# A change to a kernel

A Trainium2 kernel in raw Bass. Each change is traced through the code before it is run; then its result is given, and at the end why.

## The inputs

From the reference program:

~~~python
kernel_name = 'mk_adaln_ffn_d2_seqx_r8_230b3b'
~~~

The reference program's inputs, by name, type and shape:

~~~text
x: float32 [8, 256, 128]
itok_B_0_2: int32 [8]
itok_B_0_8: int32 [8]
L0_cond_W1: float32 [128, 32]
L0_cond_b1: float32 [32]
L0_cond_v: float32 [32]
L0_ffn_gate_weight: float32 [8, 128]
L0_ffn_w1: float32 [8, 512, 128]
L0_ffn_b1: float32 [8, 512]
L0_ffn_w2: float32 [8, 128, 512]
L0_ffn_b2: float32 [8, 128]
L1_cond_W1: float32 [10, 128, 32]
L1_cond_b1: float32 [10, 32]
L1_cond_W2: float32 [10, 32, 128]
L1_cond_b2: float32 [10, 128]
L1_cond_gamma: float32 [10, 128]
L1_cond_beta: float32 [10, 128]
L1_ffn_gate_w: float32 [128, 8]
L1_ffn_w1: float32 [8, 128, 512]
L1_ffn_b1: float32 [8, 512]
L1_ffn_w2: float32 [8, 512, 128]
L1_ffn_b2: float32 [8, 128]
L1_ffn_gamma: float32 [128]
L1_ffn_beta: float32 [128]
~~~

## The kernel

This version passes the check below. Parts that the changes do not touch are left out, as marked.

~~~python
import numpy as np
import concourse.bass as bass
from concourse import mybir
from contextlib import ExitStack
F32 = mybir.dt.float32
F32R = mybir.dt.float32r
BF16 = mybir.dt.bfloat16
F16 = mybir.dt.float16
I32 = mybir.dt.int32
U32 = mybir.dt.uint32
ACT = mybir.ActivationFunctionType
ALU = mybir.AluOpType
# ... lines 13 to 28 left out
WS, XS, HS = 64.0, 16.0, 8.0
XP = 256.0
NR = 8
FULL = [(0, 2), (0, 2)]
AT = {
# ... lines 34 to 78 left out
    "raw": 2.6,
# ... lines 80 to 113 left out
def build_adaln_ffn(nc, t, out):
# ... lines 115 to 131 left out
    with ExitStack() as ctx:
        def sb(name, shape, dt=F32):
            return ctx.enter_context(nc.sbuf_tensor(name, shape, dt))
        def sem(name):
            return ctx.enter_context(nc.semaphore(name))
# ... lines 137 to 197 left out
        xbl = sb("xbl", [128, 512], F16)
        ident16 = sb("ident16", [128, 128], F16)
        h16 = sb("h16", [128, NH, 512], F16)
        l16 = sb("l16", [128, NH, 512], F16)
        scx = nc.dram_tensor("sorted_in", [E * CAP + TS, 2 * D], F16, kind="Internal").ap()
        scy = nc.dram_tensor("sorted_out", [NTL * TS, D], F32, kind="Internal").ap()
        xs = sb("xs", [128, TA, 2 * D], F16)
        n2f = sb("n2f", [128, 4 * D])
        off16 = sb("off16", [128, E], BF16)
        OH = sb("OH", [128, 2, TA, E])
        OB = sb("OB", [128, TA, E], BF16)
        wA = sb("wA", [128, TA, 2])
        triu = sb("triu", [128, 128], BF16)
        oh2 = sb("oh2", [128, 2, 4, E])
        region = sb("region", [128, E])
        zer = sb("zer", [128, ZC * D])
        e8 = sb("e8", [128, 4, E])
        ci = sb("ci", [128, E], I32)
        idx = sb("idx", [128, 2, TA], U32)
        pk2 = sb("pk2", [128, 2, TA])
        idx2 = sb("idx2", [128, 2, TA], U32)
        it256 = sb("it256", [128, NTL])
        cmp_ = sb("cmp_", [128, NTL, E])
        cmp2 = sb("cmp2", [128, NTL, E])
        tef = sb("tef", [128, 2, NTL])
        tei = sb("tei", [128, 3, NTL], I32)
        wraw = sb("wraw", [128, 2, 1024])
        wr = wraw[:, :, :].rearrange("p a n -> p (a n)")
        xr = wr.bitcast(F16)[:, 0:NX * 512].rearrange("p (k z d) -> p k z d", k=NX, z=2)
        xt = sb("xt", [128, NX, 2 * TS], F16)
        yo = sb("yo", [128, NY, 2 * D])
        mo1 = sb("mo1", [128, 2, D])
        mo = sb("mo", [128, 2, D])
        whl = sb("whl", [128, 2 * E * 512], F16)
        wh = whl[:, 0:E * 512].rearrange("p (e n) -> p e n", e=E)
        wl = whl[:, E * 512:2 * E * 512].rearrange("p (e n) -> p e n", e=E)
        w2 = sb("w2", [128, E, 512])
        w2s = w2[:, :, :].rearrange("p e n -> p (e n)").bitcast(F16).rearrange("p (e n) -> p e n", e=E)
        yg = whl[:, :].bitcast(F32)[:, 0:2 * TA * D].rearrange("p (k d) -> p k d", d=D)
        h32 = sb("h32", [128, NH, 512])
        tmp = sb("tmp", [128, NTMP, 512])
        cw1 = sb("cw1", [D, B, A])
        cb1 = sb("cb1", [A, B])
        cw2 = sb("cw2", [128, B, D])
        fgc = sb("fgc", [D, 2])
        hTs = sb("hTs", [128, 512])
        st = sb("st", [128, 4, 6])
        mv = sb("mv", [128, 2, 4, 2])
        rs = sb("rs", [128, 2, 4])
        mhalf = sb("mhalf", [128, 4])
        n1 = sb("n1", [128, 4 * D])
        x2 = sb("x2", [128, 4 * D])
        xn32 = sb("xn32", [128, 512])
        lg = sb("lg", [128, 4, E])
        dd = sb("dd", [128, 4])
        ee = sb("ee", [128, 4])
        base = sb("base", [128, 4])
        wk = sb("wk", [128, 4, 2])
        wo = sb("wo", [128, 2, 4, E])
        c4 = sb("c4", [128, 4, 5])
        mx8 = sb("mx8", [128, 4, 8])
        ix8 = sb("ix8", [128, 4, 8], U32)
        iota8 = sb("iota8", [128, 4, E])
        oh = sb("oh", [128, 2, 4, E])
        cw = sb("cw", [128, 4, E])
        cwT = sb("cwT", [32, 128])
        bank = [ctx.enter_context(nc.psum_tensor(f"bank{i}", [128, 512], F32)) for i in range(8)]
        ld = {}
        def load_sem(name):
            ld[name] = sem("ld_" + name)
            return ld[name]
        s_m1 = sem("s_m1")
        s_g = sem("s_g")
        s_hia = sem("s_hia")
        s_hid = sem("s_hid")
        s_lo = sem("s_lo")
        s_m2 = sem("s_m2")
        s_ysv = sem("s_ysv")
        s_tmp = sem("s_tmp")
        s_tma = sem("s_tma")
# ... lines 278 to 283 stand in the diff
        s_w16 = sem("s_w16")
        s_w2b = [sem(f"s_w2b{e}") for e in range(E)]
        s_w2f = sem("s_w2f")
        t_rk = sem("t_rk")
        t_ix = sem("t_ix")
        t_pl = sem("t_pl")
        t_te = sem("t_te")
        t_z = sem("t_z")
        t_zm = sem("t_zm")
        t_sc = sem("t_sc")
        t_xr = [sem(f"t_xr{i}") for i in range(NX)]
        t_tr = sem("t_tr")
        t_xl = sem("t_xl")
        t_yo = sem("t_yo")
        t_ys = [sem(f"t_ys{i}") for i in range(NY)]
        t_yg = [sem(f"t_yg{i}") for i in range(TA)]
        t_mo1 = sem("t_mo1")
        t_mo = sem("t_mo")
        t_moe = sem("t_moe")
        t_b2 = sem("t_b2")
        s_ab = sem("s_ab")
        s_raw = [sem(f"s_raw{i}") for i in range(2)]
        s_G = [sem(f"s_G{i}") for i in range(NGS)]
        s_scr = sem("s_scr0")
        s_scr1 = [sem(f"s_scr1_{g}") for g in range(NG)]
        s_gtb = [sem(f"s_gtb{i}") for i in range(GA)]
        s_out = sem("s_out")
        p_at = sem("p_at")
        p_th = sem("p_th")
        p_sc = sem("p_sc")
        p_v = sem("p_v")
        p_m = sem("p_m")
        p_col = sem("p_col")
        p_pm = sem("p_pm")
        p_ex = sem("p_ex")
        p_po = sem("p_po")
        p_no = sem("p_no")
        p_tr = sem("p_tr")
        p_ev = sem("p_ev")
        p_lg = sem("p_lg")
        p_x = sem("p_x")
        p_row = sem("p_row")
        p_off = sem("p_off")
        p_lc = sem("p_lc")
        p_one = sem("p_one")
        b_cnt = sem("b_cnt")
        b_sum = sem("b_sum")
        b_upd = sem("b_upd")
        b_g = sem("b_g")
        b_gt = sem("b_gt")
        b_ev = sem("b_ev")
        m_h = sem("m_h")
        m_hs = sem("m_hs")
        m_xa = sem("m_xa")
        m_mv = sem("m_mv")
        m_rs = sem("m_rs")
        m_n1 = sem("m_n1")
        m_xh = sem("m_xh")
        m_xs = sem("m_xs")
        m_oh = sem("m_oh")
        m_x2 = sem("m_x2")
        m_mv2 = sem("m_mv2")
        m_rs2 = sem("m_rs2")
        m_n2 = sem("m_n2")
        m_x2T = sem("m_x2T")
        m_nT = sem("m_nT")
        m_u1 = sem("m_u1")
        m_nb = sem("m_nb")
        m_xn = sem("m_xn")
        m_sp = sem("m_sp")
        m_lg = sem("m_lg")
        m_d = sem("m_d")
        m_e = sem("m_e")
        m_dd = sem("m_dd")
        m_cw = sem("m_cw")
        m_cT = sem("m_cT")
        m_cE = sem("m_cE")
        m_one = sem("m_one")
        chain = {"dve": [sem("c_dve"), 0], "pool": [sem("c_pool"), 0], "act": [sem("c_act"), 0]}
        def link(eng, who, ins):
# ... lines 364 to 368 left out
        def at(q, pos, fn):
            Q[q].append((pos, len(Q[q]), fn))
# ... lines 371 to 405 left out
        def after(name, g):
            return PLACE[g].get(name, AT.get(name))
        terms = []
        kept = sorted(range(ND), key=lambda s: (STEPS[s][2], s))
        for s in range(NS0 + E):
            if s >= ND:
                terms.append((unit0(s) + 4 + LAG + AT["term"], "y", s))
            else:
                terms.append((4 * ND + AT["kept0"] + KEPT * kept.index(s), "y", s))
# ... lines 415 to 437 left out
        EX = [-40.0, -39.0, -38.0, -37.0, -36.0, -35.0, -34.0, -33.0]
# ... lines 439 to 472 left out
        for pos, key, free in misc:
            i = 0 if held[0][0] <= held[1][0] else 1
            mb[key] = (6 + i, held[i][1])
            held[i] = (pos + HOLD.get(key[0], 0.8), free)
# ... lines 477 to 548 left out
        def pe_m2(u):
# ... lines 550 to 552 left out
            def fn(pe):
# ... lines 554 to 580 left out
                if not SPLIT[u]:
                    j = FULL[layer].index(c)
# ... lines 583 to 585 left out
                if layer == 0:
                    j = 2 * NF + SPL0.index(c)
# ... lines 588 to 597 left out
        def act_gelu(u):
            kind, v, c = UNITS[u]
            def fn(act):
# ... lines 601 to 605 left out
                if kind == "tile":
                    for k in range(2):
                        last = act.activation(bank[u % 4][:, k * TS:k * TS + TS], bank[u % 4][:, k * TS:k * TS + TS],
                                              ACT.Gelu, bias=b1f[1][:, 2 * c + k:2 * c + k + 4 * (E - 1) + 1][:, bass.ds(r, 1)],
                                              scale=1.0 / (WS * XS))
# ... lines 611 to 614 left out
                act.activation(o, bank[u % 4][:, :],
                               ACT.Gelu if layer else ACT.Gelu_apprx_tanh,
                               bias=b1f[layer][:, e * 4 + c:e * 4 + c + 1],
                               scale=1.0 / (WS * XS) if layer else 1.0 / (WS * XP)).then_inc(s_g, 1)
            return fn
        def hi_part(q, u):
            def fn(eng):
# ... lines 622 to 626 left out
                else:
                    eng.tensor_scalar(dst, bank[u % 4][:, :], HS, None, ALU.mult).then_inc(s_hid, 1)
            return fn
        def lo_part(u):
            def fn(dve):
# ... lines 632 to 636 left out
                dve.scalar_tensor_tensor(l16[:, slot(u), :], bank[u % 4][:, :], HS, h16[:, slot(u), :],
                                         ALU.mult, ALU.subtract).then_inc(s_lo, 1)
# ... lines 639 to 657 left out
        def gated(i, v):
            def fn(dve):
# ... lines 660 to 672 left out
                dve.scalar_tensor_tensor(o, src, b2T[layer][:, e:e + 1], Gs[:, j % NGS, :], ALU.add, ALU.mult)\
# ... lines 674 to 689 left out
                    eng.wait_ge(m_xa, v + 1)
                a = acc[:, g * 512:g * 512 + 512]
                eng.tensor_tensor(a, a, tmp[:, i % NTMP, :], ALU.add).then_inc(s_acc, 1)
            return fn
        def add_moe(i, g):
            def fn(dve):
                dve.wait_ge(t_moe, 4 * g + 4)
                dve.wait_ge(s_ab, g + 1)
                dve.wait_ge(s_acc, i)
                a = acc[:, g * 512:g * 512 + 512]
                dve.tensor_tensor(a, a, bank[mb[("moe", g)][0]][:, :], ALU.add).then_inc(s_acc, 1)
            return fn
        def add_b2(g):
            def fn(dve):
                dve.wait_ge(t_b2, g + 1)
                dve.wait_ge(s_acc, max(done0[g], where[("x2", g)] + 1))
                a = acc[:, g * 512:g * 512 + 512]
                dve.tensor_tensor(a, a, bank[mb[("b2", g)][0]][:, :], ALU.add).then_inc(s_ab, 1)
            return fn
        for g in range(GA):
            at("dve", BP[g] + 0.02, add_b2(g))
        for i, (pos, kind, v) in enumerate(terms):
            if kind == "y":
                at("dve", pos, gated(i, v))
            elif kind == "x2":
                at("act", pos + AT["copied"], copied(i, kind, v))
            else:
                at("dve", pos + 0.05, add_moe(i, v))
                continue
            if i + 1 in done0.values() or (kind == "y" and v >= NS0):
                at("dve", pos + 0.05, add(i, kind, v))
            else:
                at("pool", pos + AT["add"], add(i, kind, v))
        def load_gates(j):
            ti = ys[j]
            s = terms[ti][2]
            layer, e, g, _ = STEPS[s]
            def fn(sp):
                if layer == 0:
                    sp.wait_ge(s_scr, 16)
                else:
                    sp.wait_ge(s_scr1[g], 16)
                if j >= NGS:
                    sp.wait_ge(*in_tmp(ys[j - NGS]))
                src = scr[layer][4 * g:4 * g + 4, e:e + 1, :].rearrange("t e p -> e t p")
                sp.dma_start(Gs[:, j % NGS, :].rearrange("q (t p) -> q t p", t=4),
                             src.to_broadcast([128, 4, 128])).then_inc(s_G[j % NGS], 16)
            return fn
        for j, ti in enumerate(ys):
            s = terms[ti][2]
            pos = terms[ys[j - NGS]][0] + 1.5 if j >= NGS else PG + 2
            if STEPS[s][0] == 1:
                jj = [i for i in ys if STEPS[terms[i][2]][0] == 1].index(ti)
                pos = max(pos, US + 36.2 + 2 * jj if jj < 3 else US + 42.2 + 0.1 * jj)
            at("sp", pos, load_gates(j))
        ORDER16 = [5, 6, 7, 0, 1, 2, 3, 4]
        NL = E
        def w_free(k):
            return -50.0 + 2 * k if k < 4 else -20.0 + 6.0 * (k - 4)
        P16 = 4 * ND + 6 + KEPT * ND + 2.0
        def w_pos(k):
            if k < NL:
                return w_free(k)
            return P16 + W16 * (k - NL)
        def loaded(k):
            return 16 * (k // 2 + 1)
        def raw_read(eng, k):
            if k < NL:
                eng.wait_ge(s_w, k + 1)
                eng.wait_ge(s_wv, k + 1)
            else:
                eng.wait_ge(s_w16, k - NL + 1)
        def load_w(k):
            def fn(sp):
                if k >= 2:
                    raw_read(sp, k - 2)
                src = t["w_0"][:, k, :] if k < NL else t["w_1"][:, ORDER16[k - NL], :]
                sp.dma_start(wraw[:, k % 2, :], src).then_inc(s_raw[k % 2], 16)
            return fn
        def scale_w(k):
# ... lines 770 to 780 stand in the diff
        def high_w(k):
            raw = wraw[:, k % 2, :]
            w2r, w2h, _ = w2_parts(k)
            def by_act(act):
                act.wait_ge(s_ws, k + 1)
# ... lines 786 to 792 stand in the diff
        def low_w(k):
            raw = wraw[:, k % 2, :]
            w2r, w2h, w2l = w2_parts(k)
            def fn(pool):
                pool.wait_ge(s_wh, k + 1)
                pool.tensor_tensor(wl[:, k, :], raw[:, 0:512], wh[:, k, :], ALU.subtract).then_inc(s_w, 1)
                if NF:
                    pool.tensor_scalar(w2[:, k, 0:NF * 128], raw[:, 512:512 + NF * 128], HS, None, ALU.mult)
                pool.tensor_tensor(w2l, w2r, w2h, ALU.subtract).then_inc(s_wv, 1)
            return fn
        last_kept = max(where[("y", s)] for s in range(ND))
        def w16_high(k):
            e = ORDER16[k - NL]
            def fn(act):
                act.wait_ge(s_raw[k % 2], loaded(k))
                act.wait_ge(*in_tmp(last_kept))
                act.activation(w16[:, e * 2048:e * 2048 + 1024], wraw[:, k % 2, :], ACT.Copy, scale=WS).then_inc(s_w16h, 1)
            return fn
        def w16_low(k):
            e = ORDER16[k - NL]
            def fn(dve):
                dve.wait_ge(s_w16h, k - NL + 1)
                dve.scalar_tensor_tensor(w16[:, e * 2048 + 1024:e * 2048 + 2048], wraw[:, k % 2, :], WS,
                                         w16[:, e * 2048:e * 2048 + 1024], ALU.mult, ALU.subtract).then_inc(s_w16, 1)
# ... lines 817 to 823 stand in the diff
                at("act", w_pos(k) + AT["w16h"], w16_high(k))
                at("dve", w_pos(k) + AT["w16l"], w16_low(k))
            if k:
                at("sp", -60.0 + k if k < 2 else w_pos(k - 2) + AT["raw"], load_w(k))
        def load_w2b(e):
            def fn(sp):
                if e == 0:
                    sp.wait_ge(s_m2, US)
                raw = t["w_1"][:, e, 512:1024].rearrange("p (c n) -> p c n", c=4)[:, FULL[1][0]:4:2, :]
                sp.dma_start(w2[:, e, 0:256].rearrange("p (c n) -> p c n", c=2), raw).then_inc(s_w2b[e], 16)
            return fn
        def scale_w2b(e):
            def fn(pool):
                pool.wait_ge(s_w2b[e], 16)
                pool.tensor_scalar(w2[:, e, 0:256], w2[:, e, 0:256], WS * HS, None, ALU.mult).then_inc(s_w2f, 1)
            return fn
        for e in range(E):
            at("sp", US + 8.2 + 2.0 * e, load_w2b(e))
            at("pool", US + 14.2 + 2.0 * e, scale_w2b(e))
        for name in ("c0", "c1", "ids", "xtm", "bitc", "ident", "ty", "sel", "identb", "g0"):
            load_sem(name)
        for g in range(NG):
            load_sem(f"x{g}")
        load_sem("mask")
        def load_x(eng, g):
            eng.dma_start(acc[:, g * 512:g * 512 + 512], t["xT"][:, g * 512:g * 512 + 512]).then_inc(ld[f"x{g}"], 16)
        def sp_loads(sp):
            sp.dma_start(w1c[:, :], t["w1c"]).then_inc(ld["c0"], 16)
            load_x(sp, 0)
            load_x(sp, 1)
            sp.wait_ge(ld["x0"], 16)
            sp.dma_start(maskt[:, :, :], t["maskt"].rearrange("k p c -> p k c")).then_inc(ld["mask"], 16)
            load_w(0)(sp)
            sp.dma_start(xtm[:, :, 0:D], t["xtm"]).then_inc(ld["xtm"], 16)
        def pool_loads(pool):
            pool.wait_ge(t_zm, 1)
            pool.dma_start(selr[0:B, :], t["sel"]).then_inc(ld["sel"], 16)
        def sp_loads2(sp):
            sp.dma_start(bitc[:, :], t["bitc"]).then_inc(ld["bitc"], 16)
        def act_loads(act):
            act.dma_start(ids[:, :], t["ids"].rearrange("(a n) -> a n", a=1)).then_inc(ld["ids"], 16)
            act.dma_start(cst[:, :], t["cst"]).then_inc(ld["c1"], 16)
            act.dma_start(ty[:, :], t["ids"][0:B].rearrange("(n a) -> n a", a=1)).then_inc(ld["ty"], 16)
            load_x(act, 2)
            load_x(act, 3)
            act.dma_start(ident[:, :], t["ident"]).then_inc(ld["ident"], 16)
            act.dma_start(identb[:, :], t["identb"]).then_inc(ld["identb"], 16)
            act.dma_start(gw0[:, :], t["gw0"]).then_inc(ld["g0"], 16)
            act.dma_start(b1f[0][:, :], t["b1_0"]).then_inc(ld["g0"], 16)
        at("sp", -100, sp_loads)
        at("sp", -57.5, sp_loads2)
        at("act", -101, act_loads)
        for name in ("bias", "gw1", "fgc", "iota8", "sort", "lang"):
            load_sem(name)
        def sp_consts(sp):
            for i in range(2):
                sp.dma_start(b2T[i][:, :], t[f"b2T_{i}"]).then_inc(ld["bias"], 16)
            sp.dma_start(b2f[:, :], t["b2_1"]).then_inc(ld["bias"], 16)
            sp.dma_start(b1f[1][:, :], t["b1_1"]).then_inc(ld["bias"], 16)
            sp.dma_start(gw1[:, :], t["gw1"]).then_inc(ld["gw1"], 16)
            sp.dma_start(fgc[:, :], t["fgc"]).then_inc(ld["fgc"], 16)
            sp.dma_start(iota8[:, :, :], t["iota8"]).then_inc(ld["iota8"], 16)
            sp.dma_start(triu[:, :], t["triu"]).then_inc(ld["sort"], 16)
            sp.dma_start(it256[:, :], t["it256"]).then_inc(ld["sort"], 16)
            sp.dma_start(region[:, :], t["region"]).then_inc(ld["sort"], 16)
            sp.dma_start(off16[:, :], t["off16"]).then_inc(ld["sort"], 16)
        zr = scx.rearrange("(n p c) d -> n p (c d)", p=128, c=ZC)
        def sp_zero(i):
            def fn(sp):
                if i == 0:
                    sp.wait_ge(t_zm, 3)
                sp.dma_start(zr[i, :, :], zer[:, :].bitcast(F16)).then_inc(t_z, 16)
            return fn
        def sp_lang(b):
            def fn(sp):
                if b == 0:
                    sp.wait_ge(m_one, 3)
                r = sp.value_load(lid[0:1, b:b + 1], min_val=0, max_val=LANGS - 1)
                sp.dma_start(cw1[:, b, :], t["cw1"][bass.ds(r, 1), :, :].rearrange("a p c -> p (a c)")).then_inc(ld["lang"], 16)
                sp.dma_start(cb1[:, b:b + 1], t["cb1"][bass.ds(r, 1), :].rearrange("a p -> p a")).then_inc(ld["lang"], 16)
# ... lines 904 to 911 left out
        def behind(k):
            return w_pos(k - 2) + AT["raw"] + 0.1
# ... lines 914 to 1013 left out
        def norm(b):
            def fn(dve):
# ... lines 1016 to 1021 left out
                ln(dve.tensor_tensor(rr[:, b % 2, 0, :], pb[:, D:512:256],
                                     maskt[:, mask_kind(dve, "dve", b), 512:514].rearrange("p a n -> p (a n)"), ALU.mult))
                ln(dve.reciprocal(rr[:, b % 2, 1, :], rr[:, b % 2, 0, :]))
                for j in range(2):
                    last = dve.tensor_scalar(ptm[:, b % 2, j * 128:j * 128 + 128], pb[:, j * 256:j * 256 + D],
                                             rr[:, b % 2, 1, j:j + 1], None, ALU.mult)
                last.then_inc(p_no, 1)
            return fn
        def xsplit(b):
            def fn(dve):
# ... lines 1032 to 1034 left out
                link(dve, "dve", dve.tensor_scalar(o_h, pT[:, b % 2, :], XP, None, ALU.mult))
                dve.scalar_tensor_tensor(o_l, pT[:, b % 2, :], XP, o_h, ALU.mult, ALU.subtract).then_inc(p_x, 1)
# ... lines 1037 to 1043 left out
        for b in range(B):
# ... lines 1045 to 1048 left out
            at("act", p + PD[2] if b > 1 else EX[4 + b] + 0.5, evac(b))
# ... lines 1050 to 1073 left out
        for b in range(B):
            at("pe", EX[b], exponent(b))
            at("act", EX[b] + 0.45, act_exponent(b))
        at("act", -100, act_prologue)
        def dve_prologue(dve):
# ... lines 1079 to 1083 left out
            dve.tensor_scalar(vz[:, :], vm[:, :], vc[:, 0:1], None, ALU.mult).then_inc(p_v, 1)
# ... lines 1085 to 1087 left out
            for k in range(3):
                last = dve.tensor_scalar(off_t[:, k:k + 1], ty[:, :], float(k), -BIG, ALU.is_equal, ALU.mult)
# ... lines 1090 to 1132 left out
        def bis_update(r):
            def fn(dve):
# ... lines 1135 to 1138 left out
                if r == 0:
                    ln(dve.tensor_scalar(bis[:, 0:1], o[:, 0:1], float(T_POS), None, ALU.is_lt))
                    ln(dve.tensor_scalar(bis[:, 1:2], bis[:, 0:1], -2.0, 1.0, ALU.mult, ALU.add))
                    ln(dve.tensor_scalar(bis[:, 2:3], bis[:, 0:1], float(KTH - T_POS), float(T_POS), ALU.mult, ALU.add))
                    ln(dve.tensor_scalar(L2[:, :], L32[:, :], bis[:, 1:2], None, ALU.mult))
# ... lines 1144 to 1150 left out
                ln(dve.tensor_scalar(inc_i[:, :], bis[:, 3:4], float(2 ** shift), None, ALU.mult))
# ... lines 1152 to 1157 left out
                else:
                    ln(dve.tensor_scalar(bis[:, 4:5], cur_i[:, 0:1].bitcast(F32), bis[:, 1:2], None, ALU.mult))
                    dve.scalar_tensor_tensor(G0[:, :], L32[:, :], bis[:, 4:5], L32[:, :], ALU.is_ge, ALU.mult)\
# ... lines 1161 to 1170 left out
        def gates0_ev(act):
            act.wait_ge(b_gt, 1)
            act.activation(gT0[:, :], bank[mb[("gT0", 0)][0]][:, 0:128], ACT.Copy,
                           scale=1.0 / (WS * HS)).then_inc(b_ev, 1)
# ... lines 1175 to 1180 left out
        def mid(g):
# ... lines 1182 to 1236 left out
            def dve_s1(dve):
# ... lines 1238 to 1243 left out
                for i in range(4):
                    last = dve.scalar_tensor_tensor(n1[:, i * 128:i * 128 + 128], o[:, i * 128:i * 128 + 128], mv[:, 0, i, 0:1],
                                                    gbc[:, 2 * g + i // 2, 0:D], ALU.subtract, ALU.mult)
# ... lines 1247 to 1249 left out
            def dve_s2a(dve):
                dve.wait_ge(m_n1, g + 1)
                dve.wait_ge(m_rs, g + 1)
                dve.tensor_tensor(wide(n1), wide(n1), rs[:, 0, :].unsqueeze(2).to_broadcast([128, 4, D]), ALU.mult)\
# ... lines 1254 to 1268 left out
            def dve_z(dve):
# ... lines 1270 to 1273 left out
                for i in range(4):
                    last = dve.tensor_scalar(n2f[:, i * 128:i * 128 + 128], x2[:, i * 128:i * 128 + 128], mv[:, 1, i, 0:1],
                                             rs[:, 1, i:i + 1], ALU.subtract, ALU.mult)
# ... lines 1277 to 1289 left out
            def dve_rows(dve):
                dve.wait_ge(m_xh, g + 1)
                o = bank[mb[("nb", g)][0]][:, :].rearrange("p (t d) -> p t d", t=4)
                dve.scalar_tensor_tensor(rows_of(1), o, XS, rows_of(0), ALU.mult, ALU.subtract).then_inc(m_xs, 1)
# ... lines 1294 to 1314 left out
            def dve_split(dve):
                dve.wait_ge(m_xn, g + 1)
                link(dve, "dve", dve.tensor_scalar(xbh[:, :], xn32[:, :], XS, None, ALU.mult))
                dve.scalar_tensor_tensor(xbl[:, :], xn32[:, :], XS, xbh[:, :], ALU.mult, ALU.subtract).then_inc(m_sp, 1)
# ... lines 1319 to 1377 left out
            def weights():
# ... lines 1379 to 1390 left out
                def _(dve):
                    return dve.tensor_tensor(shares(1), ee[:, :], shares(0), ALU.mult)
                @part
                def _(dve):
# ... lines 1395 to 1397 left out
                    return dve.tensor_tensor(wo[:, :, :, :], chosen_of(),
                                             w.rearrange("p t k -> p k t").unsqueeze(3).to_broadcast([128, 2, 4, E]), ALU.mult)
# ... lines 1400 to 1407 left out
            def act_cE(act):
# ... lines 1409 to 1411 left out
                act.activation(cwT[:, :], bank[mb[("cT", g)][0]][0:32, 0:128], ACT.Copy,
                               scale=1.0 if g < GA else 1.0 / (WS * HS)).then_inc(m_cE, 1)
# ... lines 1414 to 1468 left out
        def rank(g):
            sl = slice(4 * g, 4 * g + 4)
            def chosen(dve):
                dve.wait_ge(t_rk, g + 1)
                o = bank[mb[("rk", g)][0]][:, 0:4 * E].rearrange("p (t e) -> p t e", e=E)
                return dve.tensor_tensor(oh2[:, :, :, :], OH[:, :, sl, :], o.unsqueeze(1).to_broadcast([128, 2, 4, E]), ALU.mult)
# ... lines 1475 to 1492 left out
        def _(dve):
            dve.tensor_scalar(e8[:, 2, :], e8[:, 0, :], -1.0, float(CAP), ALU.mult, ALU.add)
# ... lines 1495 to 1500 left out
        def _(dve):
            dve.tensor_reduce(tef[:, 0, :], cmp_[:, :, :], AX.X, ALU.add)
            return dve.tensor_tensor(cmp2[:, :, :], cmp_[:, :, :], e8[:, 2:3, :].to_broadcast([128, NTL, E]), ALU.mult)
# ... lines 1504 to 1507 left out
        def _(dve):
            dve.tensor_scalar(tei[:, 0, :], tef[:, 0, :], float(E - 1), 2048.0, ALU.min, ALU.mult)
            dve.tensor_scalar(tei[:, 1, :], tef[:, 0, :], float(E - 1), 4.0, ALU.min, ALU.mult)
# ... lines 1511 to 1525 left out
        def _(dve):
            for k in range(2):
                last = dve.tensor_tensor(OH[:, k, :, :], OH[:, k, :, :], e8[:, 3:4, :].to_broadcast([128, TA, E]), ALU.mult)
# ... lines 1529 to 1555 left out
        def dve_b2(dve):
            dve.wait_ge(ld["bias"], 64)
            for i in range(2):
                last = dve.tensor_scalar(b2T[i][:, :], b2T[i][:, :], WS * HS, None, ALU.mult)
            link(dve, "dve", last)
        at("dve", 50.3, dve_b2)
        def tile(i):
# ... lines 1563 to 1589 left out
            def dve_y(dve):
# ... lines 1591 to 1593 left out
                dve.tensor_scalar(yo[:, i % NY, :], bank[4 + res_of[("tile", i)] % 2][:, 0:2 * D], 1.0 / (WS * HS), None,
                                  ALU.mult).then_inc(t_yo, 1)
# ... lines 1596 to 1617 left out
        def weigh(i):
            def fn(dve):
# ... lines 1620 to 1623 left out
                dve.tensor_scalar(mo1[:, i % 2, :], yg[:, n, :], wA[:, i, 0:1], None, ALU.mult).then_inc(t_mo1, 1)
                dve.wait_ge(t_mo1, i + 1)
                n += 1
                dve.scalar_tensor_tensor(mo[:, i % 2, :], yg[:, n, :], wA[:, i, 1:2], mo1[:, i % 2, :],
                                         ALU.mult, ALU.add).then_inc(t_mo, 1)
# ... lines 1629 to 1786 left out
~~~

## The check

Each version is built for the chip and then run in the instruction-level simulator with its race detector on. The run must end, and the outputs must be finite and agree with the reference within bounds. A version can fail by a data race, a semaphore race, a deadlock, NaN or inf, wrong values, a read of memory that it has not written, or a refusal by the build. The simulator fills memory that was never written with NaN and refuses most reads of bytes that still belong to an earlier tile. The race detector takes semaphore waits and drains, with what follows from them, as order. Queue order serves between TensorE's matmuls and transposes, except in the row-tile case below; on another engine it does not order a compute instruction's write after an earlier compute instruction's read, whatever the distance. It also counts as data races, when nothing orders them, two engines on one PSUM bank and 32-partition quadrant, reads included; two matmuls from different row tiles of one tiling mode into one bank and quadrant; and two Pool instructions in which different Q7 cores both read or both write the same 16 partitions, the cores being counted from each operand's start partition. A wait on an engine's compute instruction covers its earlier compute instructions. Most reads of SBUF or PSUM bytes last written under another tensor's name are refused, padding included.

## Change 1, to the kernel above

~~~diff
--- before.py
+++ after.py
@@ -278,6 +278,7 @@
         s_acc = sem("s_acc")
         s_w = sem("s_w")
         s_ws = sem("s_ws")
+        s_wp = sem("s_wp")
         s_wh = sem("s_wh")
         s_wv = sem("s_wv")
         s_w16h = sem("s_w16h")
@@ -770,11 +771,12 @@
             def fn(eng):
                 eng.wait_ge(s_raw[k % 2], loaded(k))
                 raw = wraw[:, k % 2, :]
-                if k == 0:
+                if k in SCALED:
                     eng.activation(raw, raw, ACT.Copy, scale=WS).then_inc(s_ws, 1)
                 else:
-                    eng.tensor_scalar(raw, raw, WS, None, ALU.mult).then_inc(s_ws, 1)
-            return fn
+                    eng.tensor_scalar(raw, raw, WS, None, ALU.mult).then_inc(s_wp, 1)
+            return fn
+        SCALED = {0: EX[0] - 0.5, 2: -32.2, 3: 2.5, 4: 7.5, 5: 10.6, 6: 14.5, 7: 17.5}
         def w2_parts(k):
             f, h = NF * 128, (4 - NF) * 128
             return wraw[:, k % 2, 512 + f:1024], w2s[:, k, 2 * f:2 * f + h], w2s[:, k, 2 * f + h:2 * f + 2 * h]
@@ -786,7 +788,10 @@
                 act.activation(wh[:, k, :], raw[:, 0:512], ACT.Copy)
                 act.activation(w2h, w2r, ACT.Copy).then_inc(s_wh, 1)
             def by_pool(pool):
-                pool.wait_ge(s_ws, k + 1)
+                if k in SCALED:
+                    pool.wait_ge(s_ws, sorted(SCALED).index(k) + 1)
+                else:
+                    pool.wait_ge(s_wp, 1)
                 pool.tensor_copy(wh[:, k, :], raw[:, 0:512])
                 pool.tensor_copy(w2h, w2r).then_inc(s_wh, 1)
             return by_act if k == 0 else by_pool
@@ -817,7 +822,7 @@
             return fn
         for k in range(NL + E):
             if k < NL:
-                at("act" if k == 0 else "pool", EX[0] - 0.5 if k == 0 else w_free(k) + 0.1, scale_w(k))
+                at("act" if k in SCALED else "pool", SCALED.get(k, w_free(k) + 0.1), scale_w(k))
                 at("act" if k == 0 else "pool", EX[0] - 0.4 if k == 0 else w_free(k) + 0.2, high_w(k))
                 at("pool", w_free(k) + 0.3, low_w(k))
             else:
~~~

### Trace

1. The diff, hunk by hunk.
   - Hunk 1 adds the semaphore `s_wp`.
   - Hunk 2 (`scale_w`): for `k in SCALED` the in-place scale of `wraw[:, k % 2, :]` is a ScalarE activation incrementing `s_ws`; otherwise a Pool `tensor_scalar` increments `s_wp`. `SCALED` maps k = 0, 2, 3, 4, 5, 6, 7 to positions.
   - Hunk 3 (`high_w`, `by_pool`): the Pool wait becomes an indexed `s_ws` value, or `s_wp` >= 1.
   - Hunk 4 (placement): k in `SCALED` goes to the "act" queue at its own position; k = 1 stays on Pool at `w_free(1) + 0.1`.

2. `s_wp`. The only incrementer printed is `scale_w(1)`, because k = 1 is the sole k below NL = 8 absent from `SCALED` (the indexed weights show E = 8: `ORDER16` has eight entries). The only waiter is `pool.wait_ge(s_wp, 1)` in `high_w(1)`. Its Pool position is -47.8, after the scale at -47.9. The value 1 is reached once, so no hang comes from this pair.

3. `s_ws`. Queue positions on ScalarE are -40.5, -32.2, 2.5, 7.5, 10.6, 14.5 and 17.5 for k = 0, 2, 3, 4, 5, 6, 7. They rise with k, so increments 1 to 7 come in that order. `sorted(SCALED).index(k) + 1` gives 2 for k = 2, 3 for k = 3, 5 for k = 5 and 7 for k = 7. `by_act` still waits on `k + 1` = 1 for k = 0, which is scale 0. All increments come from one engine, whose queue is strict FIFO. Can a different increment meet a wait? None of another engine remains on this semaphore, so no.

4. Name binding and operands. `fn` reads `SCALED` when the queue is emitted, and `high_w` reads it inside `by_pool`; the assignment precedes the placement loop and `EX` is assigned earlier. The activation is Copy with an immediate scale over `[128, 1024]` float32 in SBUF. ScalarE reads and writes SBUF and supports multiplication by a constant. Legal. The scale and rounding are the same multiply by 64, a power of two, so the values do not change.

5. Data order on `wraw`, k = 2, slot 0. `load_w(2)` on SP waits `s_w` >= 1 and `s_wv` >= 1, so `low_w(0)` has finished reading. `low_w(0)` waited `s_wh` >= 1, which covers the ScalarE copies of slot 0. Then ScalarE waits `s_raw[0]` >= `loaded(2)` = 32 and scales. Pool waits `s_ws` >= 2 before `tensor_copy`. `low_w(2)` reads raw on Pool after that same wait. Every pair is ordered.

6. A middle trip, k = 5, slot 1. `load_w(5)` waits `s_w` >= 4, `s_wv` >= 4. ScalarE waits `s_raw[1]` >= 48, the third load of slot 1. Pool waits `s_ws` >= 5. The last trip, k = 7, waits `s_raw[1]` >= 64 and gives `s_ws` = 7. Then `load_w(9)` waits `s_w` >= 8 and `s_wv` >= 8, so the load cannot overwrite a scale in flight. `w16_high(8)` waits 80 on `s_raw[0]`, the fifth load. Closed.

7. Deadlock question, Pool. `high_w(3)` sits at -43.8 and now waits for ScalarE position 2.5; `high_w(4)` at -19.8 waits for 7.5; `high_w(5)` at -13.8 for 10.6; `high_w(6)` at -7.8 for 14.5; `high_w(7)` at -1.8 for 17.5. Any Pool item later than -43.8 that ScalarE needs before 2.5 would close a cycle. Printed Pool work is: the adds, `scale_w2b` at US + 14.2 and later, and `pool_loads`, whose position is left out. The placement of Pool attention work, if there is any, is also left out, so this question stays open.

8. Can the adds close that cycle? Term positions start at `4 * ND + AT["kept0"]`, and `gated` needs `b2T`, which `dve_b2` scales at 50.3. The gated products therefore belong after 50.3, well past ScalarE position 17.5. The adds wait for them and are later still. No cycle there.

9. Deadlock question, SP. `load_w(5)` at -41.4 waits for `low_w(3)`, hence ScalarE 2.5. `load_w(6)` at -17.4 waits on k = 4 (7.5), `load_w(7)` at -11.4 on k = 5 (10.6), `load_w(8)` at -5.4 on k = 6 (14.5), `load_w(9)` at 0.6 on k = 7 (17.5). SP items behind these are held. The early inputs (`w1c`, x groups 0 and 1, mask, `xtm`) are at -100, and `bitc` is at -57.5. The gelu bias `b1_0`, the identities and `gw0` are on the "act" queue at -101. All precede the stall.

10. Among what may stand behind on SP: `sp_consts` (bias, `gw1`, `iota8`, sort constants), `sp_zero`, `sp_lang`, the gate loads. Of these, `b2T` feeds `dve_b2` at 50.3; the language weights and iota feed the mid-layer, and the gates feed terms after 50. None of the printed uses precedes ScalarE 17.5.

11. Self-consistency of the chain for k. ScalarE 2.5 needs load 3, which needs `low_w(1)`: Pool -47.7, whose scale is Pool's own. ScalarE 7.5 needs load 4, hence `low_w(2)`, scale at -32.2. ScalarE 10.6 needs load 5, hence scale 3 at 2.5. 14.5 needs scale 4 at 7.5; 17.5 needs scale 5 at 10.6. Each dependence points to an earlier ScalarE position. No cycle inside the chain.

12. TensorE. Could a unit before ScalarE 2.5 want expert 3? Step s starts at unit 4s, so even one expert per step puts expert 3 at unit 12, expert 4 at 16 and expert 7 at 28, after 2.5, 7.5 and 17.5. Experts 0 to 2 are scaled by -32.2, and expert 2's parts are made on Pool at -45.8, ahead of the blocked item. Closed, on the visible numbering.

13. Scale 2 at -32.2 comes after the last `act_exponent` at -32.55, and after `evac(0)` and `evac(1)` at -35.5 and -34.5, so it does not hold those back. Pool items between -45.8 and -43.8 wait for it, however. Items needed by `evac(0)` there would cycle; no printed line shows one.

14. Weighing. Counts, data order and operands close. The remaining fault would be a queue cycle through unseen Pool work between -43.8 and 2.5, or unseen SP work after -41.4. The riskiest new access is ScalarE's in-place scale of `wraw` ahead of Pool's copy; `pool.wait_ge(s_ws, sorted(SCALED).index(k) + 1)` closes it. The forecast is a pass, with deadlock as the main alternative.

Verdict before the run: it passes the check (chance of passing: 66 in 100).

### Result

The version passed the check. It also gave the right result on a Trainium2 chip.

## Why change 1 passed

A near version failed with a semaphore race:

~~~text
SemaphoreRace: Activation (I-5431) increments semaphore 111:s_ws from 2 to 3 and is not ordered after Pool (I-8395)'s wait for it >= 2, which can be met by Pool (I-8393) (incremented it to 2) and also by this update: on hardware the wait may pass after either.
~~~

From that version to this one:

~~~diff
--- before.py
+++ after.py
@@ -279,4 +279,5 @@
         s_w = sem("s_w")
         s_ws = sem("s_ws")
+        s_wp = sem("s_wp")
         s_wh = sem("s_wh")
         s_wv = sem("s_wv")
@@ -774,5 +775,5 @@
                     eng.activation(raw, raw, ACT.Copy, scale=WS).then_inc(s_ws, 1)
                 else:
-                    eng.tensor_scalar(raw, raw, WS, None, ALU.mult).then_inc(s_ws, 1)
+                    eng.tensor_scalar(raw, raw, WS, None, ALU.mult).then_inc(s_wp, 1)
             return fn
         SCALED = {0: EX[0] - 0.5, 2: -32.2, 3: 2.5, 4: 7.5, 5: 10.6, 6: 14.5, 7: 17.5}
@@ -788,5 +789,8 @@
                 act.activation(w2h, w2r, ACT.Copy).then_inc(s_wh, 1)
             def by_pool(pool):
-                pool.wait_ge(s_ws, k + 1)
+                if k in SCALED:
+                    pool.wait_ge(s_ws, sorted(SCALED).index(k) + 1)
+                else:
+                    pool.wait_ge(s_wp, 1)
                 pool.tensor_copy(wh[:, k, :], raw[:, 0:512])
                 pool.tensor_copy(w2h, w2r).then_inc(s_wh, 1)
~~~

Moving most scales to ScalarE while k = 1 stays on Pool could most easily have broken the semaphore counts. In the near version both engines incremented `s_ws`. `high_w(1)` on Pool waited for `s_ws` >= 2, meaning scales 0 and 1. ScalarE's scale of k = 2 waits only for `s_raw[0]` >= 32. Its load waits for `s_w` >= 1 and `s_wv` >= 1, which cover k = 0 alone, so nothing puts it after Pool's scale 1 or after that wait. Scales 0 and 2 could bring the count to 2 by themselves.

The message fits: an Activation update from 2 to 3 is unordered with Pool I-8395's wait, which Pool I-8393 or that update can meet. It names no k; k = 1 for the two Pool instructions and k = 2 for the update are likely, by the count. The rule is that a wait must not be one that can also be met by an increment ordered neither after it nor after the increments it counts.

Here `.then_inc(s_wp, 1)` gives Pool's only scale its own count, and `pool.wait_ge(s_wp, 1)` can be met by it alone. `s_ws` now has increments from ScalarE only, in the order k = 0, 2, 3, 4, 5, 6, 7, and `sorted(SCALED).index(k) + 1` gives 2 to 7 for k = 2 to 7. The simulator and the chip run both passed.

The trace in hindsight. The forecast was right, and steps 2 and 3 decided it: one incrementer for `s_wp`, one engine for `s_ws`, and indexed wait values that match. Step 7 is false in "Printed Pool work is: the adds, `scale_w2b` at US + 14.2 and later, and `pool_loads`": the printed code also puts `scale_w(1)`, `high_w` for k = 1 to 7 and every `low_w` on Pool; step 11 takes up their chain. Steps 7, 10 and 13 left possible queue cycles through left-out Pool or SP work; the pass settles that none deadlocks. Steps 8 and 12 rested on the assumed start of the terms and on an unseen unit numbering.

To carry over. When some increments of a shared counting semaphore move to another engine, check for each wait whether an increment from the other engine, ordered neither after it nor after the increments it counts, can also supply the count; if so, split the semaphore by engine and recount each wait's value.
